# A change to a kernel

A Trainium2 kernel in raw Bass for eight cores. Each change is traced through the code before it is run; then its result is given, and at the end why.

## The inputs

From the reference program:

~~~python
kernel_name = 'mk_seq_preln_d1_jaxref_2048_f7a346'
~~~

The reference program's inputs, by name, type and shape, before any split over the cores:

~~~text
L0_attn_x: float32 [4, 2048, 2048]
L0_attn_attn_norm_w: float32 [2048]
L0_attn_ffn_norm_w: float32 [2048]
L0_attn_qkv_w: float32 [6144, 2048]
L0_attn_o_w: float32 [2048, 2048]
L0_attn_ffn_up_w: float32 [8192, 2048]
L0_attn_ffn_down_w: float32 [2048, 4096]
L0_ffn_w_gate_up: float32 [16384, 2048]
L0_ffn_w_proj: float32 [2048, 8192]
~~~

## The kernel

This version passes the check below. Parts that the changes do not touch are left out, as marked.

~~~python
import numpy as np
import ml_dtypes
import concourse.bass as bass
import concourse.mybir as mybir
from contextlib import ExitStack
from concourse.bass_utils import run_bass_kernel_spmd
F32 = mybir.dt.float32
BF16 = mybir.dt.bfloat16
I32 = mybir.dt.int32
U8 = mybir.dt.uint8
U16 = mybir.dt.uint16
AF = mybir.ActivationFunctionType
# ... lines 13 to 15 left out
T, D, NH, HD = 1024, 2048, 16, 128
NTC, KD = 8, 16
NBLK = 4
QKV_N, UP_N, INTER, DN_K = 6144, 8192, 4096, 32
GU_N, HFF, HFF_K = 16384, 8192, 64
NGU, NPR = 128, 64
F32EPS = float(np.finfo(np.float32).eps)
RSC = float(HD ** -0.5)
ARENA_KB = 207.75
KB = 1024
MAGIC = 1.5 * 2.0 ** 23
# ... lines 27 to 33 left out
    def wait(self, n=None):
        n = self.n if n is None else n
        if n:
            self.eng.wait_ge(self.sem, n)
def build_program():
    nc = bass.Bass("TRN2", target_bir_lowering=False)
    x_in = nc.dram_tensor("x", [T, D], F32, kind="ExternalInput").ap()
# ... lines 41 to 52 left out
    idb_in = nc.dram_tensor("identb", [128, 128], BF16, kind="ExternalInput").ap()
    idf_in = nc.dram_tensor("identf", [128, 128], F32, kind="ExternalInput").ap()
    quad_in = nc.dram_tensor("quad", [128, 128], BF16, kind="ExternalInput").ap()
    out_hbm = nc.dram_tensor("out", [D, T], F32, kind="ExternalOutput").ap()
    x2_hbm = nc.dram_tensor("x2_hbm", [T, D], F32, kind="Internal").ap()
    xo1_hbm = nc.dram_tensor("xo1_hbm", [T, D], F32, kind="Internal").ap()
    st = ExitStack()
    arena = st.enter_context(nc.sbuf_tensor("arena", [128, int(ARENA_KB * KB)], U8))
    pall = st.enter_context(nc.psum_tensor("pm", [128, 4096], F32))
    pm = [pall[:, i * 512:(i + 1) * 512] for i in range(8)]
# ... lines 63 to 65 left out
    def S(name):
        if name not in sems:
            sems[name] = st.enter_context(nc.semaphore(name))
        return sems[name]
    def V(off_b, rows, cols, dtype):
        o = int(off_b)
        sz = mybir.dt.size(dtype)
        assert o % sz == 0 and o + cols * sz <= int(ARENA_KB * KB), (o, cols, dtype)
        return arena[0:rows, o:o + cols * sz].bitcast(dtype)
    stats = V(0, 128, 448, F32)
    ncol = [0]
    def scol(n=1):
        c = ncol[0]
        ncol[0] += n
        assert ncol[0] <= 448
# ... lines 81 to 91 stand in the diff
    WSPEC = (("qkv", D, QKV_N, 0, 48), ("o", D, D, 48, 64), ("dn", INTER, D, 64, 96))
    csum = {w[0]: scol() for w in WSPEC}
    isw = {w[0]: scol() for w in WSPEC}
    sw = {w[0]: scol() for w in WSPEC}
# ... lines 96 to 101 left out
    actT = tview(0, 16)
# ... lines 103 to 126 left out
    def y1_t(tc):
        return PV(32 + tc * 8, 128, D, F32)
# ... lines 129 to 137 left out
    def sv_t(j):
        return PV(32 + j * 4, 128, T, F32)
# ... lines 140 to 143 left out
    def sv_pos(j, th):
        return 2 * th + j if j < 2 else 2 * j + th
    up_order = [(0, 0), (1, 0), (0, 1), (1, 1)] + [(j, th) for j in range(2, 32) for th in range(2)]
    def svq_t(j):
        return PV(98 + j * 2, 128, T, BF16)
    svT = tview(98, 32)
    upw = [PV(164 + 4 * i, 128, 2048, BF16) for i in range(4)]
    silu_s = [PV(180 + 2 * i, 128, 512, F32) for i in range(2)]
    svmax = PV(184, 128, T, F32)
# ... lines 153 to 177 stand in the diff
    def fence_wait(e, n):
        for s in ("end_pe", "end_dve", "end_act", "end_sp"):
            e.wait_ge(S(s), n)
    def sync(e):
        consts = ((cosT.rearrange("p (c f) -> p c f", c=8), cos_in.rearrange("(c p) f -> p c f", p=128)),
                  (sinT.rearrange("p (c f) -> p c f", c=8), sin_in.rearrange("(c p) f -> p c f", p=128)),
                  (identb, idb_in), (identf, idf_in), (quad, quad_in),
                  (mask0, mask0_in), (mask1, mask1_in))
        for dst, src in consts:
            e.dma_start(out=dst, in_=src).then_inc(S("const_ld"), 16)
        for i in range(48):
            if i < 40:
                if i >= 4:
                    e.wait_ge(S("mean_abs"), i - 3)
# ... lines 192 to 194 left out
        e.wait_ge(S("tr_cp"), 16)
        e.wait_ge(S("mean_abs"), 48)
# ... lines 197 to 201 left out
        e.drain().then_inc(S("end_sp"), 1)
        fence_wait(e, 1)
# ... lines 204 to 210 left out
            load_wo(n)
        e.wait_ge(S("x2_stA"), 64)
        for n in range(24):
# ... lines 214 to 235 stand in the diff
        for i in range(2):
            e.wait_ge(S("out_st%d" % i), 16 * NJ // 2)
    def gpsimd(e):
        e.dma_start(out=anw_s, in_=anw_in).then_inc(S("anw_ld"), 16)
        for tc in range(NTC):
# ... lines 241 to 243 left out
            e.dma_start(out=x_s[b], in_=x_in[tc * 128:(tc + 1) * 128, :]).then_inc(S("x_ld%d" % b), 16)
        e.wait_ge(S("mean_abs"), 48)
        for r in range(24):
            w, p = r // 3, r % 3
            if r >= 4:
                v, q = (r - 4) // 3, (r - 4) % 3
                if q < 2:
                    e.wait_ge(S("mean_abs"), 48 + 2 * v + q + 1)
                else:
                    e.wait_ge(S("dn_part"), v + 1)
            e.dma_start(out=mring[r % 4], in_=wo_u[2 * w + p] if p < 2 else wdn_u[w]).then_inc(
# ... lines 255 to 261 stand in the diff
        def load_x(k):
            t = (k + 4) % 8
            e.dma_start(out=xrd2[k % 2], in_=x_in[t * 128:(t + 1) * 128, :]).then_inc(S("xr_ld%d" % (k % 2)), 16)
# ... lines 265 to 267 left out
        for n in range(64):
            if n >= 4:
                e.wait_ge(S("up_mm"), max(up_pos((n - 4) // 2, n % 2, 0), up_pos((n - 4) // 2, n % 2, 1)) + 1)
            e.dma_start(out=upw[n % 4], in_=wup_u[n]).then_inc(S("up_ld%d" % (n % 4)), 16)
            if 9 <= n < 25 and n % 2:
                k = (n - 9) // 2
                t = (k + 4) % 8
                e.wait_ge(S("x2_done"), k + 1)
                e.dma_start(out=x2_hbm[t * 128:(t + 1) * 128, :], in_=y1_t(t)).then_inc(
# ... lines 277 to 290 stand in the diff
        for j in range(NJ):
            e.wait_ge(S("out_ev"), 2 * j + 2)
            e.dma_start(out=out_hbm[j * 128:(j + 1) * 128, :], in_=outsc[j % 2]).then_inc(S("out_st%d" % (j % 2)), 16)
# ... lines 294 to 296 left out
    def load_xo1(e, j):
        e.dma_start(out=xo1rd[j % 2].rearrange("p (t c) -> p t c", t=8),
                    in_=xo1_hbm.rearrange("(t p) f -> p t f", p=128)[:, :, j * 128:(j + 1) * 128]).then_inc(
# ... lines 300 to 303 left out
    def transposes(e, bank, src, n):
        for j in range(n):
            i = e.transpose(ptb[bank][:, j * 128:(j + 1) * 128], src[:, j * 128:(j + 1) * 128], identb)
        return i
    def tensor(e):
        e.wait_ge(S("const_ld"), 112)
        e.wait_ge(S("ones"), 5)
        def mean_total(i, bank):
            e.wait_ge(S("csum"), i + 1)
            e.matmul(bank[:, 0:1], ones_sq, csum[WSPEC[i][0]], start=True, stop=True).then_inc(S("mean_mm"), 1)
        ntr = 0
# ... lines 315 to 323 left out
        for i in range(96):
# ... lines 325 to 331 left out
            for k in range(KD):
                mm = e.matmul(pm[i % 4][:], actT[:, k, tc, :], wq2[w % 2][:, k * 512:(k + 1) * 512],
# ... lines 334 to 365 left out
        def at_values(u):
            b, g = u // 4, u % 4
            sb = 3 * (u % 2)
            P, PT = Pb[u % 2], PTb[u % 2]
# ... lines 370 to 393 left out
        def turn_ctx(t, base):
            e.wait_ge(S("ctx_b"), t + 1)
            for hh in range(2):
                dst = pm[base + hh].bitcast(BF16)
                for j in range(8):
                    tr = e.transpose(dst[:, j * 128:(j + 1) * 128],
# ... lines 400 to 408 left out
        def rms_turn(tc):
            e.wait_ge(S("hb16"), tc + 1)
            for hh in range(2):
                if tc:
                    e.wait_ge(S("rn_cp%d" % hh), tc)
                dst = pm[1 + 2 * hh].bitcast(BF16)
                for j in range(8):
                    tr = e.transpose(dst[:, j * 128:(j + 1) * 128],
# ... lines 417 to 419 left out
        for i in range(32):
# ... lines 421 to 430 left out
            for k in range(KD):
                mm = e.matmul(pm[obank[i % 4]][:], actT[:, k, tc, :], wo2[w][:, k * 512:(k + 1) * 512],
# ... lines 433 to 436 left out
        def up_matmuls(j, g, th):
# ... lines 438 to 440 left out
            if j >= 2:
                e.wait_ge(S("up_sv" if g else "up_silu"), sv_pos(j - 2, th) + 1)
            for k in range(KD):
                mm = e.matmul(pm[(j % 2) * 4 + g * 2 + th][:], upw[n % 4][:, k * 128:(k + 1) * 128],
                              actT[:, k, th * 4:th * 4 + 4, :].rearrange("p t c -> p (t c)"),
                              start=k == 0, stop=k == KD - 1)
            mm.then_inc(S("up_mm"), 1)
# ... lines 448 to 456 left out
            up_matmuls(j, g, 0)
        for hh in range(2):
            e.wait_ge(S("rn_cp%d" % hh), 8)
# ... lines 460 to 469 stand in the diff
        tr.then_inc(S("up_maxT"), 1)
        e.wait_ge(S("up_diag"), 1)
# ... lines 472 to 528 stand in the diff
            e.wait_ge(S("tern"), n + 1)
            if n + 1 < NTU:
                group_sum(n + 1)
            if v == 2:
                e.wait_ge(S("gu_acc"), 2 * HFF_K)
                for th in range(2):
                    e.matmul(pm[6 + th][:], ones_sq, ssacc[:, th * 512:(th + 1) * 512], start=True, stop=True).then_inc(
                        S("ss_mm"), 1)
            if q == 3:
# ... lines 538 to 542 left out
                for t in range(NTC):
                    tr = e.transpose(pm[6 + t // 4][:, (t % 4) * 128:(t % 4 + 1) * 128],
                                     xo1rd[j % 2][:, t * 128:(t + 1) * 128], identf)
                tr.then_inc(S("xo1_tr"), 1)
            if q == 0 and j == 0:
                e.wait_ge(S("gu_h2"), 2 * HFF_K)
            for th in range(2):
# ... lines 550 to 552 left out
                for kk in range(16):
                    mm = e.matmul(pm[o % 5][:], kc(wqg[n % 3])[:, kk, :], h2_t(q * 16 + kk)[:, th * 512:(th + 1) * 512],
# ... lines 555 to 559 left out
    def scalar(e):
        A = Chain(e, S("a_step"))
# ... lines 562 to 567 left out
        for i in range(48):
            if i < 40:
# ... lines 570 to 572 left out
                s1, ssq, m_, var_, al, nb, r2_, tmp, m1_, mh, c_ = lnc[tc]
# ... lines 574 to 631 left out
        def at_exp(u):
            sb = 3 * (u % 2)
            P = Pb[u % 2]
# ... lines 635 to 638 left out
            for h in range(4):
                e.activation(out=P[:, h * 128:(h + 1) * 128], in_=pm[sb][:, h * 128:(h + 1) * 128], func=AF.Exp,
                             bias=bi[:, h:h + 1], scale=RSC, accum_out=rs[:, h:h + 1]).then_inc(S("at_exp"), 1)
            for h in range(4):
                e.activation(out=P[:, 512 + h * 256:512 + (h + 1) * 256],
                             in_=pm[sb + 1 + h // 2][:, (h % 2) * 256:(h % 2 + 1) * 256], func=AF.Exp,
                             bias=bi[:, 4 + h:5 + h], scale=RSC, accum_out=rs[:, 4 + h:5 + h]).then_inc(S("at_exp"), 1)
# ... lines 646 to 650 left out
        def round_wo(n):
# ... lines 652 to 657 left out
            e.activation(out=wo2[w][:, c * 2048:(c + 1) * 2048], in_=ost[n % 2], func=AF.Identity,
                         bias=cNMAG).then_inc(S("ow_a"), 1)
# ... lines 660 to 671 left out
        for tc in range(NTC + 2):
            if tc < NTC:
                ssq, rr2 = rnc[tc]
# ... lines 675 to 681 left out
                e.activation(out=rr2, in_=rr2, func=AF.Exp, scale=-0.5).then_inc(S("rn_rr2"), 1)
# ... lines 683 to 687 left out
        def sv_abs(j):
            e.wait_ge(S("up_sv"), sv_pos(j, 1) + 1)
            if j:
                e.wait_ge(S("up_max"), j)
            e.activation(out=cbc, in_=sv_t(slot(j)), func=AF.Abs).then_inc(S("up_abs"), 1)
        done = 0
        for n, (j, th) in enumerate(up_order):
            e.wait_ge(S("up_mm"), up_pos(j, 0, th) + 1)
            if j:
                e.wait_ge(S("up_sv"), sv_pos(j - 1, th) + 1)
            e.activation(out=silu_s[th], in_=pm[(j % 2) * 4 + th][:], func=AF.Silu).then_inc(S("up_silu"), 1)
            if j and th:
                sv_abs(j - 1)
                while done < min(24, 3 * (j - 7) // 2):
                    e.wait_ge(S("dm_ld%d" % (done % 4)), 16 * (done // 4 + 1))
# ... lines 703 to 723 stand in the diff
                e.wait_ge(S("tern"), n - 1)
            e.activation(out=wab[n % 2], in_=stg[n % 2], func=AF.Abs).then_inc(S("tw_abs"), 1)
        def sign_of(n, dst):
# ... lines 727 to 733 stand in the diff
        def square_of(m):
            for th in range(2):
                e.wait_ge(S("gu_h2"), 2 * m + th + 1)
                if m:
                    e.wait_ge(S("gu_acc"), 2 * m - 1 + th)
                e.activation(out=pm[6 + th][:], in_=h2_t(m)[:, th * 512:(th + 1) * 512], func=AF.Square).then_inc(
                    S("gu_sq"), 1)
        def weight(n):
# ... lines 742 to 756 stand in the diff
                if u >= 3:
                    square_of((u - 3) // 2)
        square_of(HFF_K - 1)
        weight(NGU + 2)
        weight(NGU + 3)
        for th in range(2):
            e.wait_ge(S("rr3s"), th + 1)
            a = rr3b[:, th * 512:(th + 1) * 512]
            A(e.activation(out=a, in_=a, func=AF.Ln, bias=cEPSF))
            A.wait()
            e.activation(out=a, in_=a, func=AF.Exp, scale=-0.5).then_inc(S("rr3"), 1)
# ... lines 768 to 772 left out
    TR_UP = TR_RN
    TR_Z = TR_UP
    def vector(e):
        C = Chain(e, S("v_step"))
        ntr = [0]
        def tr_copy(dst, n):
            e.wait_ge(S("tr"), ntr[0] + 1)
            e.tensor_copy(dst, ptb[ntr[0] % 2][:, 0:n * 128]).then_inc(S("tr_cp"), 1)
            ntr[0] += 1
        def ts(out, in0, s1, s2=None, op0=ALU.mult, op1=None):
            if op1 is None:
                return e.tensor_scalar(out=out, in0=in0, scalar1=s1, scalar2=s2, op0=op0)
            return e.tensor_scalar(out=out, in0=in0, scalar1=s1, scalar2=s2, op0=op0, op1=op1)
        def tt(out, a, b, op):
            return e.tensor_tensor(out=out, in0=a, in1=b, op=op)
        def red(out, in_, op, absval=False):
            return e.tensor_reduce(out=out, in_=in_, axis=AX.X, op=op, apply_absolute_value=absval)
        for c, val in ((cEPS5, 1e-5), (cEPSF, F32EPS), (cMAG, MAGIC), (cNMAG, -MAGIC), (ones_sq, 1.0)):
            e.memset(c, val).then_inc(S("ones"), 1)
        def mean_sum(i):
            name, _, _, c0, c1 = WSPEC[i]
            e.wait_ge(S("mean_abs"), min(c1, 88))
            if name == "dn":
                e.wait_ge(S("dn_part"), 8)
            red(csum[name], msum[:, c0:c1], ALU.add).then_inc(S("csum"), 1)
        def mean_scale(i, bank):
            name, rows, cols, _, _ = WSPEC[i]
            e.wait_ge(S("mean_mm"), i + 1)
            ts(isw[name], bank[:, 0:1], 1.0 / (rows * cols), 1e-5, ALU.mult, ALU.max).then_inc(S("isw"), 1)
            e.wait_ge(S("isw"), i + 1)
            e.reciprocal(sw[name], isw[name]).then_inc(S("sw"), 1)
        e.wait_ge(S("const_ld"), 112)
        e.wait_ge(S("anw_ld"), 16)
        for tc in range(NTC):
            s1, ssq, m_, var_, al, nb, r2_, tmp, m1_, mh, c_ = lnc[tc]
# ... lines 808 to 843 left out
        def qbit(name, src, dst, w, a, b, ready, mm_wait=None, st_wait=None):
            C(ts(a[:, 0:w], src[:, 0:w], sw[name], 0.5, ALU.mult, ALU.is_gt))
            C(ts(b[:, 0:w], src[:, 0:w], sw[name], -0.5, ALU.mult, ALU.is_lt))
            C.wait()
            if mm_wait is not None:
                e.wait_ge(S(mm_wait[0]), mm_wait[1])
            if st_wait is not None:
                e.wait_ge(S(st_wait[0]), st_wait[1])
            tt(dst[:, 0:w], a[:, 0:w], b[:, 0:w], ALU.subtract).then_inc(S(ready), 1)
# ... lines 853 to 919 left out
        def at_turned(u):
            sb = 3 * (u % 2)
            PT = PTb[u % 2]
# ... lines 923 to 961 left out
        def clip_wo(n):
            w, c = n // 4, n % 4
            dst = wo2[w][:, c * 2048:(c + 1) * 2048]
            e.wait_ge(S("ow_a"), n + 1)
            ts(dst, dst, 1.0, -1.0, ALU.min, ALU.max).then_inc(S("o_quant"), 1)
# ... lines 967 to 979 left out
        ctx_scale(7)
        def y1_add(i):
# ... lines 982 to 988 stand in the diff
            y1w = y1[:, w * 512:(w + 1) * 512]
            e.scalar_tensor_tensor(out=y1w, in0=pm[obank[i % 4]][:], scalar=a_o[:, tc:tc + 1], op0=ALU.mult,
                                   in1=y1w, op1=ALU.add).then_inc(S("y1_done"), 1)
# ... lines 992 to 999 left out
        for tc in range(NTC + 2):
            if tc < NTC:
                y1_add(24 + tc)
            if 1 <= tc <= NTC:
# ... lines 1004 to 1007 left out
                e.scalar_tensor_tensor(out=hb16[t % 2], in0=y1_t(t), scalar=rnc[t][1], op0=ALU.mult, in1=fnw_s,
                                       op1=ALU.mult).then_inc(S("hb16"), 1)
            if tc >= 2:
                t = tc - 2
                e.wait_ge(S("rn_tr"), 2 * t + 1)
                e.tensor_copy(actT[:, 0:8, t, :], pm[1].bitcast(BF16).rearrange("p (k c) -> p k c", k=8)).then_inc(
                    S("rn_cp0"), 1)
        def x2_add(k):
            e.wait_ge(S("xr_ld%d" % (k % 2)), 16 * (k // 2 + 1))
            y1 = y1_t((k + 4) % 8)
            tt(y1, y1, xrd2[k % 2], ALU.add).then_inc(S("x2_done"), 1)
        C(e.memset(ones128, 1.0))
        def sv_max(j):
            e.wait_ge(S("up_abs"), j + 1)
            if j == 0:
                e.tensor_copy(svmax, cbc).then_inc(S("up_max"), 1)
            else:
                e.wait_ge(S("up_max"), j)
                tt(svmax, svmax, cbc, ALU.max).then_inc(S("up_max"), 1)
        for n, (j, th) in enumerate(up_order):
            sv = sv_t(slot(j))
            if j == 16 and th == 0:
# ... lines 1030 to 1036 stand in the diff
                S("up_sv"), 1)
            if 2 <= j < 10 and th:
# ... lines 1039 to 1045 stand in the diff
            C(red(mtok[:, 4 * h:4 * h + 4], pm[h][:].rearrange("p (t c) -> p t c", t=4), ALU.max))
        C.wait()
        C(ts(mtok, mtok, 1e-5, None, ALU.max))
        C.wait()
        C(ts(inv_ssv, mtok, 1.0 / 127.0))
        C(e.reciprocal(ctok, mtok))
        C.wait()
        C(ts(ctok, ctok, 127.0))
# ... lines 1054 to 1128 stand in the diff
            w3 = kc(wab[n % 2])
            C.wait()
            C(ts(half, scl[n % 2], 0.5))
            C.wait()
            C(tt(w3, w3, over_k(half), ALU.is_gt))
            C.wait()
            C(tt(w3, w3, over_k(scl[n % 2]), ALU.mult))
            C.wait()
            e.wait_ge(S("tw_sgn"), n + 1)
# ... lines 1138 to 1149 stand in the diff
            for th in range(2):
                e.wait_ge(S("gu_sq"), 2 * m + th + 1)
                a = ssacc[:, th * 512:(th + 1) * 512]
                if m == 0:
                    e.tensor_copy(a, pm[6 + th][:]).then_inc(S("gu_acc"), 1)
                else:
                    e.wait_ge(S("gu_acc"), 2 * m - 1 + th)
                    tt(a, a, pm[6 + th][:], ALU.add).then_inc(S("gu_acc"), 1)
        def out_of(j):
# ... lines 1159 to 1161 left out
            for th in range(2):
# ... lines 1163 to 1165 left out
                a = outsc[b][:, th * 512:(th + 1) * 512]
                tt(a, pm[(2 * NGU + 2 * j + th) % 5][:], rr3b[:, th * 512:(th + 1) * 512], ALU.mult).then_inc(S("out_rd"), 1)
            e.wait_ge(S("xo1_tr"), j + 1)
            for th in range(2):
# ... lines 1170 to 1179 stand in the diff
        h2_of(HFF_K - 1)
        acc_of(HFF_K - 2)
        acc_of(HFF_K - 1)
        for n in range(NGU + 1, NTU):
            finish(n)
            if n == NGU + 2:
                for th in range(2):
                    e.wait_ge(S("ss_mm"), th + 1)
                    ts(rr3b[:, th * 512:(th + 1) * 512], pm[6 + th][:], 1.0 / HFF).then_inc(S("rr3s"), 1)
# ... lines 1189 to 1221 left out
DPERM = (16 * np.arange(128)[None, :] + np.arange(16)[:, None]).reshape(-1)
HPERM = (2048 * (np.arange(64)[:, None] // 16) + 16 * np.arange(128)[None, :] + np.arange(64)[:, None] % 16)
def host_prepare(inputs):
    f32 = np.float32
    x = np.asarray(inputs["L0_attn_x"], dtype=f32).reshape(8 * T, D)[:, DPERM]
# ... lines 1227 to 1229 left out
    dn = np.asarray(inputs["L0_attn_ffn_down_w"], f32)
    gu = np.asarray(inputs["L0_ffn_w_gate_up"], f32)
    pr = np.asarray(inputs["L0_ffn_w_proj"], f32)
# ... lines 1233 to 1239 stand in the diff
        "wq_u": np.ascontiguousarray(qkv).reshape(48, 128, 2048),
        "wo_u": np.ascontiguousarray(wo).reshape(16, 128, 2048),
        "wup_u": np.ascontiguousarray(up).reshape(64, 128, 2048),
        "wdn_u": np.ascontiguousarray(dn).reshape(32, 128, 2048),
        "wgu_u": np.ascontiguousarray(gu).reshape(NGU, 128, 2048),
        "wpr_u": np.ascontiguousarray(pr).reshape(NPR, 128, 2048),
        "anw": np.ascontiguousarray(np.broadcast_to(
            np.asarray(inputs["L0_attn_attn_norm_w"], f32)[DPERM], (128, D))),
# ... lines 1248 to 1269 left out
~~~

## The check

Each version is built for the chip and then run in the instruction-level simulator with its race detector on. The run must end, and the outputs must be finite and agree with the reference within bounds. A version can fail by a data race, a semaphore race, a deadlock, NaN or inf, wrong values, a read of memory that it has not written, or a refusal by the build. The simulator fills memory that was never written with NaN and refuses most reads of bytes that still belong to an earlier tile.

## Change 1, to the kernel above

~~~diff
--- before.py
+++ after.py
@@ -81,11 +81,11 @@
         return stats[:, c:c + n]
     cEPS5, cEPSF = V(1796, 128, 1, F32), V(1800, 128, 1, F32)
     cMAG, cNMAG = V(1804, 128, 1, F32), V(1808, 128, 1, F32)
-    identb, identf, quad = V(2336, 128, 128, BF16), V(2592, 128, 128, F32), V(3104, 128, 128, BF16)
-    ones_sq = V(3584, 128, 128, F32)
-    cosT, sinT = V(4 * KB, 128, 512, F32), V(6 * KB, 128, 1024, F32)
+    identb, identf, quad = V(1824, 128, 128, BF16), V(2080, 128, 128, F32), V(2592, 128, 128, BF16)
+    ones_sq = V(2848, 128, 128, F32)
+    cosT, sinT = V(3840, 128, 512, F32), V(5888, 128, 1024, F32)
     def PV(off_kb, rows, cols, dtype):
-        return V(10 * KB + int(off_kb * KB), rows, cols, dtype)
+        return V(9984 + int(off_kb * KB), rows, cols, dtype)
     block = st.enter_context(nc.Block())
     mask0, mask1 = PV(196.75, 128, 128, BF16), PV(197, 128, 256, BF16)
     msum = scol(96)
@@ -153,25 +153,40 @@
     cdiag, cbc = PV(188, 128, T, F32), PV(192, 128, T, F32)
     ones128 = PV(196, 128, 128, F32)
     inv_ssv, mtok, ctok = scol(8), scol(8), scol(8)
-    wfsd = [PV(162, 128, 2048, F32), PV(170, 128, 2048, F32)]
+    wfsd = [PV(162 + 8 * i, 128, 2048, F32) for i in range(2)]
     wqd = [PV(4 * i, 128, 2048, BF16) for i in range(8)]
-    qa_d, qb_d = PV(178, 128, 2048, BF16), PV(182, 128, 2048, BF16)
-    x2rd = [PV(186 + 2 * i, 128, 512, F32) for i in range(4)]
+    def xo1_t(tc):
+        return PV(32 + tc * 8, 128, D, F32)
+    def by_scalar(p):
+        return p % 4 == 3 or p % 8 == 5
+    def svq_done(p):
+        a = len([q for q in range(p + 1) if by_scalar(q)])
+        return a, p + 1 - a
     a_dn = scol(8)
-    zb16, sqs5, zscr = PV(160, 128, D, BF16), PV(164, 128, D, BF16), PV(168, 128, D, F32)
-    l3c = [[scol() for _ in range(6)] for _ in range(NTC)]
+    def covered(p):
+        return 31 - (66 + 2 * (31 - p)) // 4
+    zb16 = [PV(4 * i, 128, D, BF16) for i in range(2)]
+    sqs5 = V(3840, 128, D, BF16)
+    l3c = [[scol() for _ in range(8)] for _ in range(NTC)]
+    zT = [PV(32 - 16 * i, 128, 16 * 512, BF16).rearrange("p (k t c) -> p k t c", k=16, t=4) for i in range(2)]
+    def zbank(t):
+        return 0 if t < 4 else 6
+    def gpos(o):
+        return (0, 3, 1, 4, 2, 5)[o] if o < 6 else o
+    def gs_bank(n):
+        return pm[2 + n] if n < 2 else pm[5]
     def h2_t(m):
-        return PV(32 + m * 2, 128, T, BF16)
-    stg = [PV(160 + 8 * i, 128, 2048, F32) for i in range(2)]
-    wab = [PV(176 + 4 * i, 128, 2048, BF16) for i in range(2)]
-    wqg = [PV(184 + 4 * i, 128, 2048, BF16) for i in range(3)]
-    scl = [PV(197 + 0.25 * i, 128, 128, BF16) for i in range(2)]
-    half = PV(197.5, 128, 128, BF16)
-    ssacc = V(4 * KB, 128, T, F32)
-    silu_g = [V(8 * KB + KB * i, 128, 512, BF16) for i in range(2)]
-    xo1rd = [PV(4 * i, 128, T, F32) for i in range(2)]
-    outsc = [PV(8 + 4 * i, 128, T, F32) for i in range(2)]
-    rr3b = PV(16, 128, T, F32)
+        return PV(48 + m * 2 if m < 56 else 2 * (m - 56), 128, T, BF16)
+    stg = [PV(162 + 8 * i, 128, 2048, F32) for i in range(2)]
+    wab = [PV(178 + 4 * i, 128, 2048, BF16) for i in range(2)]
+    wqg = [PV(186 + 4 * i, 128, 2048, BF16) for i in range(3)]
+    scl = [V(7936 + 256 * i, 128, 128, BF16) for i in range(2)]
+    half = V(8448, 128, 128, BF16)
+    ssacc = V(3840, 128, T, F32)
+    silu_g = [PV(160 + i, 128, 512, BF16) for i in range(2)]
+    xo1rd = [PV(16 + 4 * i, 128, T, F32) for i in range(2)]
+    outsc = [PV(24 + 4 * i, 128, T, F32) for i in range(2)]
+    rr3b = PV(32, 128, T, F32)
     NTU, NJ = NGU + NPR, 16
     def kc(ap):
         return ap.rearrange("p (k c) -> p k c", k=16)
@@ -214,22 +229,16 @@
             if n >= 4:
                 e.wait_ge(S("mean_abs"), 64 + n - 3)
             e.dma_start(out=dring[n % 4], in_=wdn_u[8 + n]).then_inc(S("dm_ld%d" % (n % 4)), 16)
-        e.drain().then_inc(S("end_sp"), 1)
-        fence_wait(e, 2)
         for n in range(32):
-            if n >= 2:
-                e.wait_ge(S("dn_quant"), n - 1)
+            if n < 2:
+                e.wait_ge(S("up_mm"), 124 + 4 * n)
+            else:
+                e.wait_ge(S("dn_a"), n - 1)
             e.dma_start(out=wfsd[n % 2], in_=wdn_u[n]).then_inc(S("dw_ld%d" % (n % 2)), 16)
-        e.drain().then_inc(S("end_sp"), 1)
-        fence_wait(e, 3)
-        for tc in range(NTC):
-            e.dma_start(out=xo1_hbm[tc * 128:(tc + 1) * 128, :], in_=PV(32 + tc * 8, 128, D, F32)).then_inc(
-                S("xo1_st"), 16)
-        e.wait_ge(S("xo1_st"), 16 * NTC)
-        e.drain().then_inc(S("end_sp"), 1)
-        fence_wait(e, 4)
         for n in range(NTU):
-            if n >= 2:
+            if n < 2:
+                e.wait_ge(S("dn_a"), 31 + n)
+            else:
                 e.wait_ge(S("tw_sgn"), n - 1)
             e.dma_start(out=stg[n % 2], in_=wgu_u[n] if n < NGU else wpr_u[n - NGU]).then_inc(
                 S("tw_ld%d" % (n % 2)), 16)
@@ -255,7 +264,7 @@
                 S("om_ld%d" % (r % 4)), 16)
         e.wait_ge(S("at_s"), 16)
         for tc in range(NTC):
-            e.dma_start(out=y1_t(tc), in_=x_in[tc * 128:(tc + 1) * 128, :]).then_inc(S("y1x_ld%d" % tc), 16)
+            e.dma_start(out=y1_t(tc), in_=x_in[tc * 128:(tc + 1) * 128, :]).then_inc(S("tile_ld%d" % tc), 16)
         e.wait_ge(S("at_pv"), 32)
         e.dma_start(out=fnw_s, in_=fnw_in).then_inc(S("fnw_ld"), 16)
         e.wait_ge(S("o_mm"), 16)
@@ -277,14 +286,20 @@
                     S("x2_stA" if k < 4 else "x2_stB"), 16)
                 if k + 2 < 8:
                     load_x(k + 2)
-        fence_wait(e, 2)
-        for i in range(32):
-            w, tc = i // NTC, i % NTC
-            if i >= 4:
-                e.wait_ge(S("xo_add"), i - 3)
-            e.dma_start(out=x2rd[i % 4], in_=x2_hbm[tc * 128:(tc + 1) * 128, w * 512:(w + 1) * 512]).then_inc(
-                S("x2r_ld%d" % (i % 4)), 16)
-        fence_wait(e, 4)
+        e.wait_ge(S("x2_stA"), 64)
+        e.wait_ge(S("x2_stB"), 64)
+        for tc in range(NTC - 1, -1, -1):
+            na, nv = svq_done(31 - 2 * tc)
+            e.wait_ge(S("svq_a"), na)
+            e.wait_ge(S("svq_v"), nv)
+            e.dma_start(out=xo1_t(tc), in_=x2_hbm[tc * 128:(tc + 1) * 128, :]).then_inc(S("tile_ld%d" % tc), 16)
+        for tc in range(NTC):
+            e.wait_ge(S("xo_add"), 24 + tc + 1)
+            e.dma_start(out=xo1_hbm[tc * 128:(tc + 1) * 128, :], in_=xo1_t(tc)).then_inc(
+                S("xo1_st%d" % min(tc, 2)), 16)
+        e.wait_ge(S("xo1_st0"), 16)
+        e.wait_ge(S("xo1_st1"), 16)
+        e.wait_ge(S("xo1_st2"), 16 * 6)
         e.wait_ge(S("gu_mm"), 2 * NGU)
         for j in range(2):
             load_xo1(e, j)
@@ -460,10 +475,14 @@
         for j, g in ((0, 0), (0, 1), (1, 0), (1, 1)):
             up_matmuls(j, g, 1)
         for j in range(2, 32):
+            if j == 26:
+                e.wait_ge(S("up_sv"), sv_pos(24, 1) + 1)
+                mean_total(2, pm[3])
             for g in range(2):
                 for th in range(2):
+                    if (j, g, th) == (26, 1, 1):
+                        e.wait_ge(S("isw"), 3)
                     up_matmuls(j, g, th)
-        mean_total(2, pm[4])
         e.wait_ge(S("up_max"), 32)
         for t in range(NTC):
             tr = e.transpose(pm[t // 4][:, (t % 4) * 128:(t % 4 + 1) * 128], svmax[:, t * 128:(t + 1) * 128], identf)
@@ -472,57 +491,99 @@
         for th in range(2):
             e.matmul(pm[2 + th][:], ones128, cdiag[:, th * 512:(th + 1) * 512], start=True, stop=True).then_inc(
                 S("up_cbc"), 1)
-        e.drain().then_inc(S("end_pe"), 1)
-        fence_wait(e, 2)
-        for w in range(4):
+        def dn_block(w, c, tc):
+            for kk in range(4):
+                p = c * 4 + kk
+                mm = e.matmul(pm[tc][:], svT[:, 31 - p, tc, :], wqd[c][:, kk * 512:(kk + 1) * 512],
+                              start=p == 0, stop=p == DN_K - 1)
+            if c == 7:
+                mm.then_inc(S("dn_out"), 1)
+            return mm
+        def z_turn(t):
+            e.wait_ge(S("zb"), t + 1)
+            if t % 4:
+                e.wait_ge(S("z_cp"), 2 * t)
+            for h in range(2):
+                dst = pm[zbank(t) + h].bitcast(BF16)
+                for j in range(8):
+                    tr = e.transpose(dst[:, j * 128:(j + 1) * 128],
+                                     zb16[t % 2][:, h * 1024 + j * 128:h * 1024 + (j + 1) * 128], identb)
+                tr.then_inc(S("z_tr"), 1)
+        def group_sum(n):
+            e.wait_ge(S("tw_abs"), n + 1)
+            for k in range(KD):
+                mm = e.matmul(gs_bank(n)[:, 0:128], quad, kc(wab[n % 2])[:, k, :], start=k == 0, stop=k == KD - 1)
+            mm.then_inc(S("gs_mm"), 1)
+        e.wait_ge(S("up_cbc_ev"), 2)
+        for c in range(8):
+            na, nv = svq_done(4 * c + 3)
+            e.wait_ge(S("svq_a"), na)
+            e.wait_ge(S("svq_v"), nv)
+            e.wait_ge(S("dn_quant"), c + 1)
+            for tc in range(NTC):
+                mm = dn_block(0, c, tc)
+            if c < 7:
+                mm.then_inc(S("dn_free"), 1)
+        for w in range(1, 4):
             for g in range(2):
                 for c in range(8):
                     e.wait_ge(S("dn_quant"), 8 * w + c + 1)
                     for ti in range(4):
                         tc = g * 4 + ti
-                        if c == 0 and w:
+                        if c == 0:
                             e.wait_ge(S("xo_add"), 8 * (w - 1) + tc + 1)
-                        for kk in range(4):
-                            k = c * 4 + kk
-                            mm = e.matmul(pm[tc][:], svT[:, k, tc, :], wqd[c][:, kk * 512:(kk + 1) * 512],
-                                          start=k == 0, stop=k == DN_K - 1)
-                        if c == 7:
-                            mm.then_inc(S("dn_out"), 1)
+                        mm = dn_block(w, c, tc)
                     if g == 1 and c < 7:
                         mm.then_inc(S("dn_free"), 1)
-        e.drain().then_inc(S("end_pe"), 1)
-        fence_wait(e, 3)
-        for tc in range(NTC):
-            e.wait_ge(S("zb"), tc + 1)
-            for h in range(2):
-                e.wait_ge(S("tr_cp"), ntr - 1)
-                transposes(e, ntr % 2, zb16[:, h * 1024:(h + 1) * 1024], 8).then_inc(S("tr"), 1)
-                ntr += 1
-        e.drain().then_inc(S("end_pe"), 1)
-        fence_wait(e, 4)
-        def group_sum(n):
-            e.wait_ge(S("tw_abs"), n + 1)
-            for k in range(KD):
-                mm = e.matmul(pm[5][:, 0:128], quad, kc(wab[n % 2])[:, k, :], start=k == 0, stop=k == KD - 1)
-            mm.then_inc(S("gs_mm"), 1)
+                    if w == 3 and g == 1:
+                        if c == 2:
+                            e.wait_ge(S("xo_add"), 28)
+                            z_turn(0)
+                        elif c == 3:
+                            group_sum(0)
+                        elif c == 4:
+                            z_turn(1)
+                        elif c == 5:
+                            z_turn(2)
+                        elif c == 6:
+                            group_sum(1)
+                        elif c == 7:
+                            z_turn(3)
         def bank_free(o):
             if o < 2 * NGU:
                 e.wait_ge(S("gu_h2" if (o // 2) % 2 else "gu_silu"), 2 * (o // 4) + o % 2 + 1)
             else:
                 e.wait_ge(S("out_rd"), o - 2 * NGU + 1)
-        group_sum(0)
-        for u in range(NGU):
+        def gu_matmuls(u, th):
+            o = 2 * u + th
+            if o >= 5:
+                bank_free(o - 5)
+            for k in range(KD):
+                mm = e.matmul(pm[o % 5][:], kc(wqg[u % 3])[:, k, :],
+                              zT[th][:, k, :, :].rearrange("p t c -> p (t c)"), start=k == 0, stop=k == KD - 1)
+            mm.then_inc(S("gu_mm"), 1)
+        e.wait_ge(S("z_cp"), 8)
+        e.wait_ge(S("tern"), 1)
+        gu_matmuls(0, 0)
+        e.wait_ge(S("xo_add"), 32)
+        z_turn(4)
+        group_sum(2)
+        e.wait_ge(S("tern"), 2)
+        gu_matmuls(1, 0)
+        z_turn(5)
+        e.wait_ge(S("tern"), 3)
+        gu_matmuls(2, 0)
+        z_turn(6)
+        z_turn(7)
+        group_sum(3)
+        e.wait_ge(S("z_cp"), 16)
+        for u in range(3):
+            gu_matmuls(u, 1)
+        for u in range(3, NGU):
             e.wait_ge(S("tern"), u + 1)
             group_sum(u + 1)
             for th in range(2):
-                o = 2 * u + th
-                if o >= 5:
-                    bank_free(o - 5)
-                for k in range(KD):
-                    mm = e.matmul(pm[o % 5][:], kc(wqg[u % 3])[:, k, :],
-                                  actT[:, k, th * 4:th * 4 + 4, :].rearrange("p t c -> p (t c)"),
-                                  start=k == 0, stop=k == KD - 1)
-                mm.then_inc(S("gu_mm"), 1)
+                gu_matmuls(u, th)
         for v in range(NPR):
             n = NGU + v
             j, q = v // 4, v % 4
@@ -703,21 +764,54 @@
                     mean_unit(64 + done, dring[done % 4], dring[done % 4], 72 + done)
                     done += 1
         sv_abs(31)
-        e.drain().then_inc(S("end_act"), 1)
-        e.drain().then_inc(S("end_act"), 1)
-        fence_wait(e, 3)
-        for tc in range(NTC):
-            s1, ssq, m_, var_, al, nb = l3c[tc]
+        def dn_round(n):
+            w, c = n // 8, n % 8
+            e.wait_ge(S("dw_ld%d" % (n % 2)), 16 * (n // 2 + 1))
+            A(e.activation(out=wfsd[n % 2], in_=wfsd[n % 2], func=AF.Identity, scale=sw["dn"], bias=cMAG))
+            A.wait()
+            if w == 0:
+                e.wait_ge(S("up_mm"), 128)
+            elif c < 7:
+                e.wait_ge(S("dn_free"), 7 * (w - 1) + c + 1)
+            else:
+                e.wait_ge(S("dn_out"), 8 * w)
+            e.activation(out=wqd[c], in_=wfsd[n % 2], func=AF.Identity, bias=cNMAG).then_inc(S("dn_a"), 1)
+        def svq_round(p):
+            sv = sv_t(31 - p)
+            na, nv = svq_done(covered(p))
+            e.wait_ge(S("sv_sc"), svq_done(p)[0])
+            e.wait_ge(S("svq_a"), na)
+            e.wait_ge(S("svq_v"), nv)
+            A(e.activation(out=sv, in_=sv, func=AF.Identity, bias=cMAG))
+            A.wait()
+            e.activation(out=svq_t(31 - p), in_=sv, func=AF.Identity, bias=cNMAG).then_inc(S("svq_a"), 1)
+        e.wait_ge(S("sw"), 3)
+        for c in range(8):
+            dn_round(c)
+            for kk in range(4):
+                if by_scalar(4 * c + kk):
+                    svq_round(4 * c + kk)
+        for n in range(8, 32):
+            dn_round(n)
+        def part_sq(tc):
             if tc:
-                e.wait_ge(S("l3_ssq"), tc)
-            e.activation(out=sqs5, in_=PV(32 + tc * 8, 128, D, F32), func=AF.Square, accum_out=ssq).then_inc(
-                S("l3_ssq"), 1)
+                e.wait_ge(S("l3_part"), tc)
+            e.activation(out=sqs5[:, 0:1536], in_=xo1_t(tc)[:, 0:1536], func=AF.Square,
+                         accum_out=l3c[tc][1]).then_inc(S("l3_part"), 1)
+        def last_sums(tc):
+            s1, ssq, m_, var_, al, nb, s1b, ssqb = l3c[tc]
+            e.wait_ge(S("xo_add"), 24 + tc + 1)
+            xo = xo1_t(tc)[:, 1536:2048]
+            e.wait_ge(S("l3_part"), NTC)
+            e.wait_ge(S("l3_ssq"), 2 * tc)
+            e.activation(out=sqs5[:, 0:512], in_=xo, func=AF.Square, accum_out=ssqb).then_inc(S("l3_ssq"), 1)
+            e.activation(out=sqs5[:, 512:1024], in_=xo, func=AF.Identity, accum_out=s1b).then_inc(S("l3_ssq"), 1)
+        def norm_scale(tc):
+            s1, ssq, m_, var_, al, nb, s1b, ssqb = l3c[tc]
             e.wait_ge(S("l3_var"), tc + 1)
             A(e.activation(out=al, in_=var_, func=AF.Ln, bias=cEPS5))
             A.wait()
             e.activation(out=al, in_=al, func=AF.Exp, scale=-0.5).then_inc(S("l3_al"), 1)
-        e.drain().then_inc(S("end_act"), 1)
-        fence_wait(e, 4)
         def abs_of(n):
             e.wait_ge(S("tw_ld%d" % (n % 2)), 16 * (n // 2 + 1))
             if n >= 2:
@@ -727,7 +821,7 @@
             e.activation(out=dst, in_=stg[n % 2], func=AF.Sign).then_inc(S("tw_sgn"), 1)
         def silu_of(m):
             for th in range(2):
-                e.wait_ge(S("gu_mm"), 4 * m + th + 1)
+                e.wait_ge(S("gu_mm"), gpos(4 * m + th) + 1)
                 if m:
                     e.wait_ge(S("gu_h2"), 2 * m - 1 + th)
                 e.activation(out=silu_g[th], in_=pm[(4 * m + th) % 5][:], func=AF.Silu).then_inc(S("gu_silu"), 1)
@@ -742,15 +836,28 @@
             abs_of(n)
             if n >= 3:
                 if n - 3 < NGU:
-                    e.wait_ge(S("gu_mm"), 2 * (n - 2))
+                    e.wait_ge(S("gu_mm"), max(gpos(2 * (n - 3)), gpos(2 * (n - 3) + 1)) + 1)
                 elif (n - 3) % 4 == 3:
                     e.wait_ge(S("pr_out"), 2 * ((n - 3 - NGU) // 4 + 1))
                 else:
                     e.wait_ge(S("pr_mm"), 3 * ((n - 3 - NGU) // 4) + (n - 3) % 4 + 1)
             sign_of(n, wqg[n % 3])
-        for n in range(2):
-            weight(n)
-        for u in range(NGU):
+        e.wait_ge(S("xo_add"), 24)
+        for tc in range(4):
+            part_sq(tc)
+        weight(0)
+        for tc in range(4, 8):
+            part_sq(tc)
+        for tc in range(4):
+            last_sums(tc)
+            norm_scale(tc)
+            if tc == 1:
+                weight(1)
+        weight(2)
+        for tc in range(4, 8):
+            last_sums(tc)
+            norm_scale(tc)
+        for u in range(1, NGU):
             weight(u + 2)
             if u % 2:
                 silu_of((u - 1) // 2)
@@ -982,7 +1089,7 @@
             w, tc = i // NTC, i % NTC
             y1 = y1_t(tc)
             if w == 0:
-                e.wait_ge(S("y1x_ld%d" % tc), 16)
+                e.wait_ge(S("tile_ld%d" % tc), 16)
                 C(ts(y1, y1, lnc[tc][2], lnc[tc][4], ALU.subtract, ALU.mult))
                 C.wait()
             e.wait_ge(S("o_mm"), i + 1)
@@ -1030,7 +1137,7 @@
                 e.wait_ge(S("x2_stA"), 64)
                 e.wait_ge(S("x2_stB"), 64)
             if j == 24 and th == 0:
-                e.wait_ge(S("mean_abs"), 88)
+                mean_sum(2)
             e.wait_ge(S("up_silu"), sv_pos(j, th) + 1)
             e.wait_ge(S("up_mm"), up_pos(j, 1, th) + 1)
             tt(sv[:, th * 512:(th + 1) * 512], silu_s[th], pm[(j % 2) * 4 + 2 + th][:], ALU.mult).then_inc(
@@ -1039,7 +1146,8 @@
                 x2_add(j - 2)
             if j and th:
                 sv_max(j - 1)
-        mean_sum(2)
+            if j == 25 and th:
+                mean_scale(2, pm[3])
         sv_max(31)
         e.wait_ge(S("up_maxT"), 1)
         for h in range(2):
@@ -1054,75 +1162,81 @@
         C.wait()
         tt(cdiag.rearrange("p (t c) -> p t c", t=8), identf.unsqueeze(1).broadcast_to([128, 8, 128]),
            ctok.unsqueeze(2).broadcast_to([128, 8, 128]), ALU.mult).then_inc(S("up_diag"), 1)
-        mean_scale(2, pm[4])
         for th in range(2):
             e.wait_ge(S("up_cbc"), th + 1)
-            C(e.tensor_copy(cbc[:, th * 512:(th + 1) * 512], pm[2 + th][:]))
-        for j in range(31, -1, -1):
-            sv = sv_t(j)
-            C.wait()
-            C(tt(sv, sv, cbc, ALU.mult))
-            C.wait()
-            C(ts(svq_t(j), sv, MAGIC, MAGIC, ALU.add, ALU.subtract))
-        e.drain().then_inc(S("end_dve"), 1)
-        fence_wait(e, 2)
+            e.tensor_copy(cbc[:, th * 512:(th + 1) * 512], pm[2 + th][:]).then_inc(S("up_cbc_ev"), 1)
+        e.wait_ge(S("up_cbc_ev"), 2)
+        def sv_scaled(p):
+            sv = sv_t(31 - p)
+            if by_scalar(p):
+                tt(sv, sv, cbc, ALU.mult).then_inc(S("sv_sc"), 1)
+                return 0
+            return C(tt(sv, sv, cbc, ALU.mult))
+        def svq_out(p, step):
+            if not by_scalar(p):
+                C.wait(step)
+                if p:
+                    na, nv = svq_done(covered(p))
+                    e.wait_ge(S("svq_a"), na)
+                    e.wait_ge(S("svq_v"), nv)
+                ts(svq_t(31 - p), sv_t(31 - p), MAGIC, MAGIC, ALU.add, ALU.subtract).then_inc(S("svq_v"), 1)
+        def dn_clip(n):
+            c = n % 8
+            e.wait_ge(S("dn_a"), n + 1)
+            ts(wqd[c], wqd[c], 1.0, -1.0, ALU.min, ALU.max).then_inc(S("dn_quant"), 1)
+        step = sv_scaled(0)
+        for p in range(32):
+            nxt = sv_scaled(p + 1) if p < 31 else 0
+            svq_out(p, step)
+            step = nxt
+            if p % 4 == 3:
+                dn_clip(p // 4)
         for tc in range(NTC):
             C(ts(a_dn[:, tc:tc + 1], inv_ssv[:, tc:tc + 1], isw["dn"]))
         C.wait()
-        def dn_weight(n):
-            w, c = n // 8, n % 8
-            e.wait_ge(S("dw_ld%d" % (n % 2)), 16 * (n // 2 + 1))
-            if n:
-                e.wait_ge(S("dn_quant"), n)
-            if w and c < 7:
-                freed = ("dn_free", 7 * (w - 1) + c + 1)
-            elif w:
-                freed = ("dn_out", 8 * w)
+        def dn_add(w, tcs):
+            for tc in tcs:
+                xo = xo1_t(tc)[:, w * 512:(w + 1) * 512]
+                e.wait_ge(S("dn_out"), w * NTC + tc + 1)
+                if w == 0:
+                    e.wait_ge(S("tile_ld%d" % tc), 32)
+                e.scalar_tensor_tensor(out=xo, in0=pm[tc][:], scalar=a_dn[:, tc:tc + 1], op0=ALU.mult, in1=xo,
+                                       op1=ALU.add).then_inc(S("xo_add"), 1)
+        for c in range(7):
+            dn_clip(8 + c)
+        dn_add(0, range(8))
+        dn_clip(15)
+        for w in range(1, 3):
+            dn_add(w, range(4))
+            for c in range(7):
+                dn_clip(8 * (w + 1) + c)
+            dn_add(w, range(4, 8))
+            dn_clip(8 * (w + 1) + 7)
+        def norm_stats(tc):
+            s1, ssq, m_, var_, al, nb, s1b, ssqb = l3c[tc]
+            e.wait_ge(S("l3_ssq"), 2 * tc + 2)
+            C(ts(m_, s1, s1b, 1.0 / D, ALU.add, ALU.mult))
+            C(ts(ssq, ssq, ssqb, 1.0 / D, ALU.add, ALU.mult))
+            C.wait()
+            C(ts(var_, m_, m_))
+            C.wait()
+            tt(var_, ssq, var_, ALU.subtract).then_inc(S("l3_var"), 1)
+        def norm_out(tc):
+            s1, ssq, m_, var_, al, nb, s1b, ssqb = l3c[tc]
+            e.wait_ge(S("l3_al"), tc + 1)
+            if tc < 2:
+                e.wait_ge(S("dn_free"), 7 * 3 + tc + 1)
             else:
-                freed = None
-            qbit("dn", wfsd[n % 2], wqd[c], 2048, qa_d, qb_d, "dn_quant", freed)
-        def dn_add(w, g):
-            for ti in range(4):
-                tc = g * 4 + ti
-                i = w * NTC + tc
-                e.wait_ge(S("dn_out"), i + 1)
-                e.wait_ge(S("x2r_ld%d" % (i % 4)), 16 * (i // 4 + 1))
-                e.scalar_tensor_tensor(out=PV(32 + tc * 8, 128, D, F32)[:, w * 512:(w + 1) * 512], in0=pm[tc][:],
-                                       scalar=a_dn[:, tc:tc + 1], op0=ALU.mult, in1=x2rd[i % 4],
-                                       op1=ALU.add).then_inc(S("xo_add"), 1)
-        for c in range(8):
-            dn_weight(c)
-        for w in range(4):
-            dn_add(w, 0)
-            if w < 3:
-                for c in range(8):
-                    dn_weight(8 * (w + 1) + c)
-            dn_add(w, 1)
-        e.drain().then_inc(S("end_dve"), 1)
-        fence_wait(e, 3)
-        for tc in range(NTC):
-            s1, ssq, m_, var_, al, nb = l3c[tc]
-            xo = PV(32 + tc * 8, 128, D, F32)
-            C(red(s1, xo, ALU.add))
-            C.wait()
-            C(ts(m_, s1, 1.0 / D))
-            C.wait()
-            C(ts(var_, m_, m_))
-            e.wait_ge(S("l3_ssq"), tc + 1)
-            C(ts(ssq, ssq, 1.0 / D))
-            C.wait()
-            tt(var_, ssq, var_, ALU.subtract).then_inc(S("l3_var"), 1)
-            C(ts(zscr, xo, m_, None, ALU.subtract))
-            C.wait()
-            e.wait_ge(S("l3_al"), tc + 1)
-            if tc:
-                e.wait_ge(S("tr"), TR_Z + 2 * tc)
-            ts(zb16, zscr, al).then_inc(S("zb"), 1)
-            e.wait_ge(S("zb"), tc + 1)
-            for k0 in (0, 8):
-                tr_copy(actT[:, k0:k0 + 8, tc, :], 8)
-        e.drain().then_inc(S("end_dve"), 1)
-        fence_wait(e, 4)
+                e.wait_ge(S("z_tr"), 2 * (tc - 1))
+            ts(zb16[tc % 2], xo1_t(tc), m_, al, ALU.subtract, ALU.mult).then_inc(S("zb"), 1)
+        def z_keep(tc):
+            if tc == 0:
+                e.wait_ge(S("xo1_st0"), 16)
+                e.wait_ge(S("xo1_st1"), 16)
+            for h in range(2):
+                e.wait_ge(S("z_tr"), 2 * tc + h + 1)
+                e.tensor_copy(zT[tc // 4][:, 8 * h:8 * h + 8, tc % 4, :], pm[zbank(tc) + h].bitcast(BF16).rearrange(
+                    "p (k c) -> p k c", k=8)).then_inc(S("z_cp"), 1)
         def over_k(ap):
             return ap.unsqueeze(1).broadcast_to([128, 16, 128])
         def quantize(n, dst):
@@ -1138,12 +1252,12 @@
             tt(dst, wab[n % 2], dst, ALU.mult).then_inc(S("tern"), 1)
         def finish(n):
             e.wait_ge(S("gs_mm"), n + 1)
-            C(ts(scl[n % 2], pm[5][:, 0:128], 1.0 / 64.0, 1e-8, ALU.mult, ALU.max))
+            C(ts(scl[n % 2], gs_bank(n)[:, 0:128], 1.0 / 64.0, 1e-8, ALU.mult, ALU.max))
             quantize(n, wqg[n % 3])
         def h2_of(m):
             for th in range(2):
                 e.wait_ge(S("gu_silu"), 2 * m + th + 1)
-                e.wait_ge(S("gu_mm"), 4 * m + 2 + th + 1)
+                e.wait_ge(S("gu_mm"), gpos(4 * m + 2 + th) + 1)
                 tt(h2_t(m)[:, th * 512:(th + 1) * 512], silu_g[th], pm[(4 * m + 2 + th) % 5][:], ALU.mult).then_inc(
                     S("gu_h2"), 1)
         def acc_of(m):
@@ -1170,10 +1284,40 @@
                 a = outsc[b][:, th * 512:(th + 1) * 512]
                 e.wait_ge(S("out_rd"), 2 * j + th + 1)
                 tt(a, a, pm[6 + th][:], ALU.add).then_inc(S("out_ev"), 1)
+        for tc in range(NTC):
+            C(red(l3c[tc][0], xo1_t(tc)[:, 0:1536], ALU.add))
+        C.wait()
+        dn_add(3, range(4))
+        norm_stats(0)
+        norm_out(0)
+        norm_stats(1)
+        norm_out(1)
+        z_keep(0)
         finish(0)
-        for u in range(NGU):
+        norm_stats(2)
+        z_keep(1)
+        norm_out(2)
+        norm_stats(3)
+        z_keep(2)
+        norm_out(3)
+        finish(1)
+        z_keep(3)
+        dn_add(3, range(4, 8))
+        norm_stats(4)
+        norm_out(4)
+        finish(2)
+        for tc in range(5, 8):
+            norm_stats(tc)
+            norm_out(tc)
+            z_keep(tc - 1)
+        z_keep(7)
+        e.wait_ge(S("xo1_st2"), 16 * 6)
+        finish(3)
+        for u in range(3, NGU):
             finish(u + 1)
-            if u % 2 == 0 and u >= 2:
+            if u == 3:
+                h2_of(0)
+            if u % 2 == 0 and u >= 4:
                 h2_of((u - 2) // 2)
                 if u >= 4:
                     acc_of((u - 4) // 2)
@@ -1233,7 +1377,7 @@
     gu = gu.reshape(2, HFF, D)[:, HPERM].reshape(2, 64, 128, 128, 16).transpose(1, 0, 3, 4, 2)
     qkv = qkv.T[DPERM].reshape(4, 4, 128, 12, 512).transpose(3, 0, 2, 1, 4)
     wo = wo.T[:, DPERM].reshape(4, 4, 128, 4, 512).transpose(3, 0, 2, 1, 4)
-    dn = dn.T[:, DPERM].reshape(32, 128, D)[(np.arange(32) + 16) % 32].reshape(8, 4, 128, 4, 512).transpose(3, 0, 2, 1, 4)
+    dn = dn.T[:, DPERM].reshape(32, 128, D)[(47 - np.arange(32)) % 32].reshape(8, 4, 128, 4, 512).transpose(3, 0, 2, 1, 4)
     up = up[:, DPERM].reshape(2, 32, 128, 16, 128).transpose(1, 0, 4, 3, 2)
     pr = pr[DPERM].reshape(16, 128, 4, 128, 16).transpose(0, 2, 3, 4, 1)
     shared = {
~~~

### Trace

1. The diff, hunk by hunk.
 - Constants shift down: identb at 1824, ones_sq at 2848, cosT/sinT at 3840/5888, PV base 9984.
 - Views: wfsd 162..178 KiB, xo1_t 32..96, zb16[2] at 0/4, sqs5 at V(3840), zT at 32 and 16, h2_t from 48, stg 162, wab 178, wqg 186..198, scl/half at 7936..8704, silu_g 160, plus rr3b, xo1rd and outsc.
 - SP: fences 2 to 4 go; waits become `up_mm` and `dn_a`.
 - gpsimd: x2 reloads become whole tiles on `tile_ld`; xo1 stores move here.
 - PE: mean_total(2) moves to j == 26 in pm[3]; dn loops, z_turn and gu order change.
 - ACT: dn_round, svq_round, part_sq, last_sums, norm_scale.
 - DVE: svq split, dn_clip, dn_add in place, norm_*, z_keep.
 - Host: the dn row-chunk permutation.

2. Space. stats ends at 1792 and cNMAG at 1812. identb 1824..2080, identf ..2592, quad ..2848, ones_sq ..3360, cosT 3840..5888, sinT ..9984: no overlap among them. The last view, wqg[2], spans PV 194..198 KiB and ends at 9984+202752 = 212736 = 207.75 KiB exactly, which V's assert admits. l3c grows by 16 columns; most scol calls are unseen, so that total cannot be formed.

3. Host order. The slice at p holds chunk (47-p)%32 = ((31-p)+16)%32, and PE pairs `svT[:, 31 - p, ...]` with wqd slice p. The old code paired index k with chunk (k+16)%32. The same pairs are multiplied.

4. mean_total in pm[3]. Bank 3 belongs to even j, g=1, th=1. Its j=24 value is released by the `up_sv` wait, sv_pos(24,1)+1 = 50. DVE runs mean_sum(2) at j=24 and mean_scale after (25,1); `isw` 3 precedes (26,1,1). DVE at 25 needs only matmuls issued earlier, so there is no cycle. mean_sum(2) keeps the old `mean_abs` 88 wait.

5. svq overlays. svq for p sits at 160-2p KiB, inside sv tile (66+2(31-p))//4. p=0: outside sv (160..162). p=1: tile 31, covered 0. p=3: tile 30, covered 1. p=31: tile 16, covered 15. Both `svq_a` and `svq_v` are waited for, so neither engine writes over an unread sv tile. ACT reads sv after `sv_sc`. If Chain's call returned None, `C.wait(None)` would wait for the newest step, which is also safe. The xo1_t(tc) load waits svq_done(31-2*tc), covering tiles 2tc and 2tc+1; svq starts at 98, above xo1's end at 96.

6. dn weights. wfsd[0] loads after `up_mm` 124, wfsd[1] after 128. Rounds 0..7 write wqd (old actT) after `up_mm` 128. Could upw[1] at 168..172 or upw[2] still be read when wfsd[0] (162..170) lands? Its unit n=61 serves j=30, and 124 counts all of j≤30, so upw[0] and upw[1] (n=60, 61) are free. wfsd[1] (170..178) waits 128, covering n=62 and 63. Later rounds wait `dn_free` 7(w-1)+c+1 or `dn_out` 8w, then `dn_quant` gates PE.

7. DVE order: clips 8..14, dn_add(0), clip 15, then per w: adds 0..3, seven clips, adds 4..7, last clip. For w=2, clip 24 needs dn_a 25, hence dn_free 15, which is PE w=2, g=1, c=0; its xo_add waits concern w=1 only. This progresses.

8. The z banks. z_turn(0..3) uses pm[0..1] after `xo_add` 28, group sums 0 and 1 use pm[2] and pm[3], and dn still holds pm[4..7]. z_turn(4..7) uses 6 and 7 after `xo_add` 32. zb16[0], zb16[1] overlay wqd[0], wqd[1], released by dn_free 22 and 23, posted at w=3 c=0 and c=1, before z_turn(0) in c=2. zT[0] covers xo1_t(0) and (1): z_keep(0) waits both stores, and norm_out(0) and (1) come before it on DVE.

9. gu order: o = 0,2,4,1,3,5, so gpos is (0,3,1,4,2,5), as written. o=5 needs gu_silu 1; ACT reaches silu_of(0) after weight(3), whose gu_mm 4 is met by o=1, before o=5. o=7 needs gu_h2 1, from DVE at u==3 after finish(4), whose group_sum(4) precedes it on PE. No cycle.

10. Now the reads replacing the old statistics. Before, `C(red(s1, xo, ALU.add))` followed `e.drain().then_inc(S("end_dve"), 1)` and `fence_wait(e, 3)`; these are removed. Now, right after dn_clip(31):
 `C(red(l3c[tc][0], xo1_t(tc)[:, 0:1536], ALU.add))`.
 Columns 1024..1535 of tile tc are written by DVE's own dn_add(2, ...), posting xo_add 17..24. Which wait orders write and read? The candidates follow.
 - dn_clip(31) waits dn_a 32. ACT's round 31 waits `dn_out` 24, from PE's w=2 matmuls. Those wait xo_add up to 16 and dn_quant up to 24, all posted before dn_add(2) begins.
 - dn_clip(24..30) wait dn_a 25..31, from dn_free 15..21: again PE w=2.
 - PE's waits on xo_add 17..24 come in w=3, after dn_out 24.
 - ACT waits xo_add 24 before part_sq, but after dn_a 32; DVE has waited on nothing from that point yet.
 - The C.wait follows the eight reductions.
 So DVE has no path from xo_add 17..24 to the reductions.

11. Does queue order suffice? The Trainium skill's VectorE page says the DRAIN does not make a same-engine read-after-write safe, and that a semaphore or one intervening DVE op removes the staleness seen. Here clip 31 and earlier reductions intervene, so values would probably be right. The detector, however, judges ordering: the kernel waits on its own posts for such reads, as in `e.wait_ge(S("up_max"), j)`, `e.wait_ge(S("gu_acc"), 2 * m - 1 + th)` and `e.wait_ge(S("isw"), i + 1)`. The unordered pair stands on every schedule.

12. The remaining statistics. ACT's part_sq waits xo_add 24; last_sums waits 25+tc; norm_out reads xo1_t after l3_ssq/l3_al, which carry ACT's xo_add wait back to DVE. m_, ssq and var_ have C.wait between. sqs5 is ordered by l3_part and l3_ssq; ssacc over it comes after norm_stats(7). Stores to xo1_hbm wait xo_add 25+tc.

13. Weighing. Overlays, banks and cycles close; the one open place is DVE reducing xo1_t[:, 0:1536] with no wait for its own dn_add(2) writes, met on every schedule. The forecast is a data race in SBUF between dn_add(2, ...) and the reductions, with some doubt about how strictly the detector treats one engine's own queue.

Verdict before the run: it fails with a data race (chance of passing: 27 in 100).

### Result

The version failed with a data race.

~~~text
RaceCondition: Single-core race (core 0)
READ(arena) without proper synchronization with prior op WRITE(arena) which is DVE instruction #1001, but this READ is only synchronized with DVE instructions through #1000.
Prior Instruction I-23954 : DVE TensorScalarPtr out=[dt.float32@arena_set+11712:[[53184, 128], [1, 512]]] in=[dt.float32@pm_set:[[4096, 128], [1, 512]], dt.float32@arena_set+333:[[53184, 128], [1, 1]], dt.float32@arena_set+11712:[[53184, 128], [1, 512]]] op0=AluOpType.mult reverse0=False op1=AluOpType.add reverse1=False apply_transpose=False is_tensor_scalar_addr=False is_scalar_tensor_tensor=True is_tensor_tensor_scan=False negate_second_output=False  update:S[xo_add]++1
Current Instruction I-23985 : DVE TensorReduce out=[dt.float32@arena_set+341:[[53184, 128], [1, 1]]] in=[dt.float32@arena_set+10688:[[53184, 128], [1, 1536]]] op=AluOpType.add axis=AxisListType.X apply_absolute_value=False  update:S[v_step]++1
~~~

## Trying a fix

Step 10 found it. Write #1001, at byte 46848, is `dn_add(2, ...)` on tile 0, column 1024; the `TensorReduce` reads from byte 42752. `xo_add` 24 must precede the reductions. `z_keep(0)` also overwrites tile 1 without waiting for `norm_out(1)`'s read; `zb` 2 covers that.

~~~diff
--- before.py
+++ after.py
@@ -1232,4 +1232,5 @@
         def z_keep(tc):
             if tc == 0:
+                e.wait_ge(S("zb"), 2)
                 e.wait_ge(S("xo1_st0"), 16)
                 e.wait_ge(S("xo1_st1"), 16)
@@ -1285,4 +1286,5 @@
                 e.wait_ge(S("out_rd"), 2 * j + th + 1)
                 tt(a, a, pm[6 + th][:], ALU.add).then_inc(S("out_ev"), 1)
+        e.wait_ge(S("xo_add"), 24)
         for tc in range(NTC):
             C(red(l3c[tc][0], xo1_t(tc)[:, 0:1536], ALU.add))
~~~

The three earlier `dn_add` passes post exactly 24 counts, so the first wait orders all eight reductions after every column they read. Both `zb` posts precede `z_keep(0)`, so neither wait can deadlock: DVE's earlier instructions supply both counts. No space or value changes. The doubt left is a second fault behind the first, in the z banks, the sv overlays or left-out lines; the traced orders there close, so passing is likely. Chance of passing: 83 in 100.

The patched version passed the check.

The pass confirms that the patched version, which was not run on a chip, holds with both waits. The `xo_add` wait cures the reported race for the check and gives up nothing of the change. It only holds DVE's reductions until the last add of `dn_add(2, ...)` has completed. The `zb` wait closes a gap that the code shows between `norm_out(1)`'s read and `z_keep(0)`'s write. No run tested it alone, so the check's need for it is not proven.

## Why change 1 failed

The rule that decides the case comes from the message: for this check, DVE's queue order alone does not order a write before a later read, and DVE needs a wait for a count that follows the write, or an explicit drain between the two. The Trainium skill's VectorE page also asks for more than the DRAIN, but one intervening DVE op removed the staleness it measured, and clip 31 or more stands between here. Before the change, `e.drain().then_inc(S("end_dve"), 1)` and `fence_wait(e, 3)` protected these lines.

On a chip. Only the checker objects to this; by the code and the pages no harm to the result on a chip follows (not run).

The trace in hindsight. The forecast was right, and step 10 decided it with the columns, the reductions and the missing wait.

Step 13 is false in "the one open place". zT[0] spans 32..48 KiB, and `z_keep(0)` at h = 1 writes 40..48, which `norm_out(1)` reads as xo1_t(1). The z_tr 2 it waits for carries only zb 1, and the wait on `xo1_st1` carries only xo_add 26. Step 8 closed this by "come before it on DVE", which is queue order alone. The patched version adds `e.wait_ge(S("zb"), 2)` there. No run shows whether the check would have reported this read before a write.

The result settles step 13's doubt for a write before a read: the check does judge one engine's own queue. Step 2 rightly left the scol total open, since it rests on left-out lines.

To carry over. When a drain and fence between two phases are removed, list each Vector read of bytes that the same engine wrote earlier, and find the semaphore wait that covers that write, since this check does not accept queue order between a write and a later read. An overwrite of bytes that the engine read earlier is worth listing too, though no run here shows that the check asks for a wait there.
